# A change to a kernel

A Trainium2 kernel in raw Bass. Each change is traced through the code before it is run; then its result is given, and at the end why.

## The inputs

The reference program's inputs, by name, type and shape:

~~~text
x: float32 [50000, 128]
src: int32 [25000]
dst: int32 [25000]
edge_attr_128: float32 [25000, 128]
edge_attr_16: float32 [25000, 16]
edge_attr_4: float32 [25000, 4]
edge_type_5: int32 [25000]
node_vec1: float32 [50000, 1]
L0_gnn_W: float32 [4, 128, 128]
L0_gnn_We: float32 [4, 128, 128]
L0_gnn_att_src: float32 [4, 128]
L0_gnn_att_dst: float32 [4, 128]
L0_gnn_att_edge: float32 [4, 128]
L0_gnn_bias: float32 [4, 128]
L0_gnn_ln_gamma: float32 [4, 128]
L0_gnn_ln_beta: float32 [4, 128]
L1_gnn_relvecs: float32 [3, 5, 128]
L1_gnn_lin_w: float32 [3, 128, 128]
L1_gnn_lin_b: float32 [3, 128]
L1_gnn_ln_w: float32 [3, 128]
L1_gnn_ln_b: float32 [3, 128]
L2_gnn_Ws0: float32 [128, 128]
L2_gnn_Wn0: float32 [128, 128]
L2_gnn_b0: float32 [128]
L2_gnn_Ws1: float32 [128, 128]
L2_gnn_Wn1: float32 [128, 128]
L2_gnn_b1: float32 [128]
L2_gnn_Ws2: float32 [128, 128]
L2_gnn_Wn2: float32 [128, 128]
L2_gnn_b2: float32 [128]
L3_gnn_W_sc0: float32 [32, 32]
L3_gnn_W_sc1: float32 [32, 32]
L3_gnn_W_l10: float32 [32, 32]
L3_gnn_W_l11: float32 [32, 32]
L3_gnn_W_mlp1: float32 [16, 64]
L3_gnn_W_mlp2: float32 [64, 128]
L3_gnn_W_l2a: float32 [32, 32]
L3_gnn_W_l2b: float32 [32, 32]
L3_gnn_W_l2c: float32 [32, 32]
L3_gnn_W_l2d: float32 [32, 32]
L3_gnn_A0: float32 [32, 1]
L3_gnn_A1: float32 [32, 1]
~~~

## The kernel

This version passes the check below. Parts that the changes do not touch are left out, as marked.

~~~python
from contextlib import ExitStack
import concourse.bass as bass
from concourse import mybir
F32 = mybir.dt.float32
U8 = mybir.dt.uint8
I32 = mybir.dt.int32
U32 = mybir.dt.uint32
ALU = mybir.AluOpType
ACT = mybir.ActivationFunctionType
AX_X = mybir.AxisListType.X
P = 128
D = 128
KT = 4
BLOCK = P * KT
# ... lines 15 to 19 left out
TW = 132
# ... lines 21 to 24 left out
REC = 32
# ... lines 26 to 33 left out
        self.eng, self.sem, self.base, self.per, self.k = eng, sem, i * per, per, 0
# ... lines 35 to 48 left out
        self.n, self.i, self.m, self.s2, self.s4, self.t4 = n, i, m, m % 2, m % 4, i + m // 4
class Pass:
# ... lines 51 to 58 left out
    def sb(self, name, shape, dt=F32):
        return self.ctx.enter_context(self.nc.sbuf_tensor(f"{self.name}_{name}", shape, dt))
    def ps(self, name, banks=1):
        return self.ctx.enter_context(self.nc.psum_tensor(f"{self.name}_{name}", [P, 512] if banks == 1 else [P, banks, 512], F32))
    def sem(self, name):
        self.owned.append(self.nc.alloc_semaphore(f"{self.name}_{name}"))
        return self.owned[-1]
# ... lines 66 to 69 left out
def spread(ap, n):
    return ap.unsqueeze(1).to_broadcast([ap.shape[0], n, ap.shape[1]])
def fan(ap, n):
    return ap.unsqueeze(2).to_broadcast([ap.shape[0], ap.shape[1], n])
def backward(ap):
    (ps, pn), (fs, fn) = ap.ap
    return bass.AP(ap.tensor, ap.offset + fs * (fn - 1), [[ps, pn], [-fs, fn]])
def done(eng, sem, b, back=0):
    if not isinstance(b.n, int) or b.n >= back:
        eng.wait_ge(sem, b.n + (1 - back))
def landed(eng, sems, b, back=0, each=16):
    if not isinstance(b.n, int) or b.n >= back:
        eng.wait_ge(sems[b.s4], (b.t4 + (1 if back == 0 else 0)) * each)
# ... lines 83 to 109 left out
        self.kn = kn
# ... lines 111 to 119 left out
        kn, a, ld = self.kn, self.kn.a, self.ld
# ... lines 121 to 144 left out
        kn, W, Wt, brow, ln, mean, beta_mean, bfan = self.kn, self.W, self.Wt, self.brow, self.ln, self.mean, self.beta_mean, self.bfan
        Wg, cg = kn.Wg, kn.cg
        st = Chain(v, self.ch, 0, 40)
# ... lines 148 to 174 left out
class PlainConstants:
    N_LD = 15 + 1 + 3 + 2
    def __init__(self, kn, q):
        self.kn = kn
        self.br, self.lw, self.bb, self.B = (q.sb(n, [P, 3, D]) for n in ("br", "lw", "bb", "B"))
        self.nbb, self.tc = q.sb("nbb", [P, 2, D]), q.sb("tc", [P, 2, D])
# ... lines 181 to 185 left out
        kn, a, ld = self.kn, self.kn.a, self.ld
# ... lines 187 to 199 left out
        kn = self.kn
# ... lines 201 to 207 left out
    def vector(self, v):
        kn, br, lw, bb, B, nbb, tc, b2, m, bn, mv, rs = (self.kn, self.br, self.lw, self.bb, self.B, self.nbb, self.tc, self.b2, self.m, self.bn,
                                                         self.mv, self.rs)
        st = Chain(v, self.ch, 0, 100)
# ... lines 212 to 250 left out
class Kernel:
# ... lines 252 to 256 left out
        self.NP = self.NBLK * BLOCK
# ... lines 258 to 269 left out
    def slot_at(self, ap, base, n, f0=0, f1=None):
        v = ap[base:base + self.ND, f0:f1 if f1 else ap.shape[1]]
        return v.rearrange("(b p k) d -> b p k d", p=P, k=KT)[bass.ds(n, 1)].rearrange("b p k d -> (b p) k d")
    def build(self):
        nc, C, K, NP, ND, HALF, KG = self.nc, self.C, self.K, self.NP, self.ND, self.HALF, self.KG
# ... lines 275 to 281 left out
        self.n0 = self.dram("n0_rows", (NP + ND, D))
# ... lines 283 to 285 left out
        self.st = [self.dram(f"sage_rows{l}", (NP + ND, D)) for l in range(3)]
        self.hTs = [self.dram(f"sage_slots_t{l}", (KG, P, BLOCK)) for l in range(3)]
# ... lines 288 to 290 left out
        with ExitStack() as ctx:
            def keep(name, shape, dt=F32):
                return ctx.enter_context(nc.sbuf_tensor(name, shape, dt))
# ... lines 294 to 306 left out
            with ExitStack() as gat:
# ... lines 308 to 329 left out
                self.H = gat.enter_context(nc.sbuf_tensor("H", [P, K, T0W], F32))
                self.lt = gat.enter_context(nc.sbuf_tensor("logit_terms", [P, 2, K], F32))
                self.pw = gat.enter_context(nc.sbuf_tensor("pw", [P, K], F32))
# ... lines 333 to 389 left out
    def records(self):
        a, C, G, K, NP, rec_s, ident = self.a, self.C, self.G, self.K, self.NP, self.rec_s, self.ident
        ND = self.ND
        NJ = NP // P
        with Pass(self.nc, "rec") as q:
# ... lines 395 to 417 left out
            def _(sp):
# ... lines 419 to 427 left out
                def store(b):
                    sp.wait_ge(recr, 1)
                    done(sp, dk, b)
                    rows = self.rec_d.rearrange("(g k p) w -> g p k w", k=KT, p=P)[bass.ds(b.n, 1)].rearrange("g p k w -> (g p) k w")
# ... lines 432 to 529 left out
    def order(self):
        a, C, G, ident, rec_d = self.a, self.C, self.G, self.ident, self.rec_d
        moved = self.dram("records_moved", (C * P, REC))
        with Pass(self.nc, "order") as q:
# ... lines 534 to 540 left out
            before = q.sb("before", [P, BLOCK])
# ... lines 542 to 614 left out
    def graph(self):
        K, KG, HALF, ND, ident, rec_s = self.K, self.KG, self.HALF, self.ND, self.ident, self.rec_s
        RW = P + 2
        with Pass(self.nc, "graph") as q:
            rl = q.sb("rl", [HALF, 2, RW, REC])
            d = q.sb("d", [HALF, 2, RW])
            before = q.sb("before", [HALF, 2, P], U8)
# ... lines 622 to 638 left out
            pr, pc = q.ps("rows", 4), q.ps("cols")
# ... lines 640 to 644 left out
            pt, pa, pc_ = pr[:, 0, :], pr[:, 1, :], pr[:, 2, :]
# ... lines 646 to 656 left out
            def _(sp):
                for g in range(2):
                    rows = bass.AP(rec_s.tensor, rec_s.offset + g * HALF * P * REC, [[P * REC, HALF], [1, RW * REC]])
                    sp.dma_start(rl[:, g, :, :].rearrange("r m w -> r (m w)"), rows).then_inc(ld, 16)
                sp.wait_ge(sbr, 1)
                sp.dma_start(by_row(self.same_d), before[:, :, :]).then_inc(sbst, 16)
# ... lines 663 to 718 left out
            def _(v):
# ... lines 720 to 727 left out
                v.tensor_tensor(before[:, :, :], own, prv, ALU.is_equal).then_inc(sbr, 1)
# ... lines 729 to 817 left out
    def dense0(self):
        a, K, NP, NBLK, ident = self.a, self.K, self.NP, self.NBLK, self.ident
        FULL = GB + TW
        with Pass(self.nc, "x") as q:
# ... lines 822 to 827 left out
            xin, stored = q.sems("rows_in", 4), q.sems("stored", 4)
# ... lines 829 to 832 left out
            def _(sp):
# ... lines 834 to 836 left out
                def store(b):
                    done(sp, xm, b)
                    sp.dma_start(self.dense_at(self.t0w, b.n, 0, FULL), row[:, b.s4]).then_inc(stored[b.s4], 16)
                sp.dma_start(na[:, :], a["node_vec1"]).then_inc(nin, 16)
                times(sp, [(load, 0), (store, 4)], NBLK)
                for j in range(4):
                    sp.wait_ge(stored[j], len(range(j, NBLK, 4)) * 16)
# ... lines 844 to 864 left out
            def _(act):
                def keep(b):
                    done(act, tr, b)
                    done(act, mm_, b, 2)
                    act.activation(xT[:, b.s2, :], pT[b.s2][:, :], ACT.Copy).then_inc(tk, 1)
# ... lines 870 to 887 left out
    def end_norm(self, q):
# ... lines 889 to 891 left out
        gr, va, bs, ag, s2, rr2, gate, nb, nm = (q.sem(n) for n in ("gamma_done", "x_added", "stats_made", "aggregated", "deviation2_ready",
                                                                 "scale2_ready", "gate", "shift_ready", "normed"))
        return e, xin, gr, va, bs, ag, s2, rr2, gate, nb, nm
    def end_steps(self, parts, y_of, rr, y_ready, r_ready, x_at, stored, gamma_row):
        e, xin, gr, va, bs, ag, s2, rr2, gate, nb, nm = parts
# ... lines 897 to 901 left out
        def gamma(v):
            def step(b):
# ... lines 904 to 911 left out
                last.then_inc(gr, 1)
# ... lines 913 to 952 left out
        def norm(act):
# ... lines 954 to 963 left out
    def soft(self, l):
        K, HALF, ident, H = self.K, self.HALF, self.ident, self.H
# ... lines 966 to 1042 left out
    def slots(self, l):
        K, KG, NP, ND, ident, H, HALF = self.K, self.KG, self.NP, self.ND, self.ident, self.H, self.HALF
        end = l == 3
        with Pass(self.nc, f"d{l}") as q:
# ... lines 1047 to 1051 left out
            ve, sd, rr = (q.sb(n, [P, 4, KT]) for n in ("ve", "sd", "rr"))
            pT = [q.ps(f"T{j}") for j in range(2)]
            pS = q.ps("S")
            hin, stored = q.sems("rows_in", 4), q.sems("stored", 4)
            ow, um, tr, scn, sq, ssm, vr, sdm, rrd = (q.sem(n) for n in ("own_weighed", "weighed", "turned", "summed", "squares_made", "squares_summed",
                                                                        "variance_ready", "deviation_ready", "scale_ready"))
            if end:
                pY = [q.ps(f"Y{j}") for j in range(2)]
                xx, vv, n0 = q.sb("xx", [P, 4, KT, D]), q.sb("vv", [P, 4, KT, D]), q.sb("n0", [P, 4, KT, D])
# ... lines 1061 to 1063 left out
            else:
                res = q.sb("res", [P, 4, KT, TW])
# ... lines 1066 to 1072 left out
            pt = q.ps("total_p")
# ... lines 1074 to 1078 left out
            def _(sp):
                def load(b):
                    done(sp, um, b, 4)
                    sp.dma_start(hs[:, b.s4], self.slot_at(here, base, b.n, f0, f0 + D)).then_inc(hin[b.s4], 16)
                def store(b):
                    if end:
                        done(sp, nm, b)
                        sp.dma_start(self.slot_at(self.n0, NP, b.n), n0[:, b.s4]).then_inc(stored[b.s4], 16)
                    else:
                        done(sp, om, b)
                        sp.dma_start(self.slot_at(self.tab[l + 1], NP, b.n), res[:, b.s4]).then_inc(stored[b.s4], 16)
                def load_x(b):
                    done(sp, sq2, b, 4)
                    sp.dma_start(xx[:, b.s4], self.slot_at(self.d0, 0, b.n, XB, XB + D)).then_inc(xin[b.s4], 16)
                times(sp, [(load, 0), (store, 12), (load_x, 5)] if end else [(load, 0), (store, 11)], KG)
                for j in range(4):
                    sp.wait_ge(stored[j], len(range(j, KG, 4)) * 16)
            @block.tensor
            def _(pe):
# ... lines 1098 to 1115 left out
                def rows(b):
# ... lines 1117 to 1144 left out
            def _(act):
# ... lines 1146 to 1150 left out
                def square(b):
                    done(act, scn, b)
                    done(act, ssm, b, 2)
                    act.activation(sqT[:, b.s2, :], yT[:, b.s4, :], ACT.Square, scale=D ** -0.5).then_inc(sq, 1)
                def deviation(b):
# ... lines 1156 to 1166 left out
                def heads(b):
                    done(act, om, b)
                    act.activation(self.asad[:, bass.ds(b.n * KT, KT), :], res[:, b.s4, :, AS:AD + 1], ACT.Copy).then_inc(ac, 1)
# ... lines 1170 to 1182 left out
            def _(v):
# ... lines 1184 to 1209 left out
                def weigh(b):
# ... lines 1211 to 1215 left out
                    last.then_inc(um, 1)
                def run_sums(b):
# ... lines 1218 to 1222 left out
                    v.tensor_tensor_scan(yT[:, b.s4, :], self.same[:, bass.ds(b.n * BLOCK, BLOCK)], pT[b.s2][:, :],
                                         0.0 if first else yT[:, (b.m - 1) % 4, BLOCK - 1:BLOCK], ALU.mult, ALU.add).then_inc(scn, 1)
                def variance(b):
                    done(v, ssm, b)
                    done(v, sdm, b, 4)
                    v.tensor_tensor(ve[:, b.s4, :], pS[:, 0:KT], self.te2[:, bass.ds(b.n * KT, KT)], ALU.add).then_inc(vr, 1)
                def scale(b):
                    done(v, sdm, b)
                    done(v, va if end else rsc, b, 4)
                    v.reciprocal(rr[:, b.s4, :], sd[:, b.s4, :]).then_inc(rrd, 1)
                def out(b):
                    done(v, rsc, b)
                    v.tensor_tensor(res[:, b.s4], res[:, b.s4], spread(self.cg[:, l + 1, :], KT), ALU.add).then_inc(om, 1)
# ... lines 1236 to 1247 left out
                def norm(b):
                    done(v, rr2, b)
                    landed(v, stored, b, 4)
                    v.tensor_tensor(n0[:, b.s4], vv[:, b.s4], fan(r2[:, b.s4, :], D), ALU.mult).then_inc(nm, 1)
# ... lines 1252 to 1255 left out
    def plain_tiles(self):
        keep = self.keep
        self.cvec = keep("cvec", [P, D])
        self.Ws, self.Wn = keep("Ws", [P, 3, D]), keep("Wn", [P, 3, D])
        self.sb = keep("sage_b", [P, 3])
        self.Wl = keep("Wl", [P, 2 * D])
        self.nak = keep("nak", [P, self.NBLK * KT])
    def constants(self, relation):
        a, K, NP, ND, nc, keep = self.a, self.K, self.NP, self.ND, self.nc, self.keep
# ... lines 1265 to 1267 left out
        self.Wr, self.br, self.lw = short("Wr", [P, 3, D]), short("br", [P, 3, D]), short("lw", [P, 3, D])
        self.nbb, self.bb2 = short("nbb", [P, 2, D]), short("bb2", [P, D])
        self.relv = short("relv", [8, 3, D])
        self.idx2 = short("idx2", [P, K], U32)
        with Pass(nc, "const") as q:
# ... lines 1273 to 1276 left out
            pn = q.sb("pn", [P, 2])
# ... lines 1278 to 1283 left out
            def _(sp):
                sp.dma_start(self.Wr[:, :, :], a[L1 + "lin_w"].rearrange("l i o -> i l o")).then_inc(ld, 16)
                for l in range(3):
                    sp.dma_start(self.br[:, l, :], a[L1 + "lin_b"][l].partition_broadcast(P)).then_inc(ld, 16)
                    sp.dma_start(self.lw[:, l, :], a[L1 + "ln_w"][l].partition_broadcast(P)).then_inc(ld, 16)
# ... lines 1289 to 1296 left out
            def _(pool):
                pool.iota(pn[:, 0:1], [[1, 1]], base=ND, channel_multiplier=1, allow_small_or_imprecise_dtypes=True)
                pool.iota(pn[:, 1:2], [[1, 1]], base=ND, channel_multiplier=1, allow_small_or_imprecise_dtypes=True).then_inc(ir, 1)
            @block.vector
            def _(v):
                st = Chain(v, ch, 0, 100)
                v.wait_ge(ir, 1)
                st.run(v.tensor_scalar(pn[:, 0:1], pn[:, 0:1], -1.0, None, ALU.mult))
                st.run(v.tensor_copy(fx[:, 0, :], self.idx[:, :]))
                st.run(v.tensor_scalar(fx[:, 0, :], fx[:, 0, :], float(-NP), None, ALU.add))
                st.run(v.tensor_scalar(fx[:, 1, :], fx[:, 0, :], 0.0, None, ALU.is_ge))
                st.run(v.tensor_scalar(fx[:, 0, :], fx[:, 0, :], pn[:, 0:1], None, ALU.add))
                st.run(v.tensor_tensor(fx[:, 0, :], fx[:, 0, :], fx[:, 1, :], ALU.mult))
                st.run(v.tensor_scalar(fx[:, 0, :], fx[:, 0, :], pn[:, 1:2], None, ALU.add))
# ... lines 1311 to 1314 left out
                def centre(x, to):
                    st.run(v.tensor_reduce(to, x, AX_X, ALU.add))
                    st.run(v.tensor_scalar(to, to, -1.0 / D, None, ALU.mult))
                    return fan(to, D)
                for w, o in ((self.Wr, 0), (self.br, 3)):
# ... lines 1320 to 1323 left out
                st.run(v.tensor_tensor(self.Wo[:, :, 0:D], self.Wo[:, :, 0:D], centre(self.Wo[:, :, 0:D], m[:, 9:11]), ALU.add))
                for l in range(2):
                    v.tensor_scalar(self.nbb[:, l, :], bb[:, l, :], -1.0, None, ALU.mult)
                    st.run(v.tensor_tensor(self.relv[:, l + 1, :], self.relv[:, l + 1, :], bb8[:, l, :], ALU.add))
class Stream:
    def sync(self, sp):
        return []
    def stores_landed(self, sp):
        pass
    def gpsimd(self, pool):
        pass
    def tensor(self, pe):
        return []
    def scalar(self, act):
        return []
    def vector(self, v):
        return []
    def last_tensor(self, pe):
        pass
    def last_vector(self, v):
        pass
def all_landed(eng, sems, n):
    r = len(sems)
    for j in range(r):
        eng.wait_ge(sems[j], len(range(j, n, r)) * 16)
def run_scan(v, kn, b, out, before, rows):
    first = isinstance(b.n, int) and b.n == 0
    return v.tensor_tensor_scan(out, kn.same[:, bass.ds(b.n * BLOCK, BLOCK)], rows, 0.0 if first else before, ALU.mult, ALU.add)
class RelSlots(Stream):
    def __init__(self, kn, q, l):
        self.kn, self.l, self.last = kn, l, l == 2
# ... lines 1355 to 1369 stand in the diff
        (self.mtm, self.mtk, self.scn, self.wm, self.shd, self.yn, self.ym, self.sq, self.sdm, self.rrd) = (
            q.sem(n) for n in ("messages_made", "messages_kept", "summed", "product_made", "shares_ready", "next_bias_added", "mixed",
                               "squares_made", "deviation_ready", "scale_ready"))
        if self.last:
# ... lines 1374 to 1383 stand in the diff
                q.sem(n) for n in ("store_gate", "x_beta", "out_turned", "out_kept", "rows_made", "rows_kept"))
        else:
            self.u = q.sb("u", [P, 4, KT, D])
            self.un, self.um = q.sem("normed"), q.sem("result_ready")
    def sync(self, sp):
        kn, l = self.kn, self.l
        def load(b):
            done(sp, self.mtm, b, self.Y)
            sp.dma_start(self.oh[:, b.m % self.Y, :], kn.oh_d[:, bass.ds(b.n * BLOCK, BLOCK)]).then_inc(self.ohin[b.s4], 16)
        def load_prev(b):
            done(sp, self.ym, b, 4)
            sp.dma_start(self.prev[:, b.s4], kn.slot_at(kn.ry[l - 1], 0, b.n)).then_inc(self.pin[b.s4], 16)
        def load_x(b):
            done(sp, self.parts[3], b, 4)
            sp.dma_start(self.parts[0]["xx"][:, b.s4], kn.slot_at(kn.n0, kn.NP, b.n)).then_inc(self.parts[1][b.s4], 16)
        def store_y(b):
            done(sp, self.yn, b)
            sp.dma_start(kn.slot_at(kn.ry[l], 0, b.n), self.yb[:, b.s4]).then_inc(self.ystored[b.s4], 16)
        def store(b):
            done(sp, self.um, b)
            sp.dma_start(kn.slot_at(kn.rt[l + 1], 0, b.n), self.u[:, b.s4]).then_inc(self.stored[b.s4], 16)
# ... lines 1405 to 1414 stand in the diff
        for s in (self.tstored, self.rstored) if self.last else (self.stored, self.ystored):
            all_landed(sp, s, self.kn.KG)
    def gpsimd(self, pool):
        kn, l = self.kn, self.l
        table, index, n = (kn.n0, kn.idx, kn.NP + kn.ND) if l == 0 else (kn.rt[l], kn.idx2, kn.ND + P)
        bound = pool.to_reg(n - 1)
        for g in range(kn.KG):
            if g >= 4:
                pool.wait_ge(self.mtm, g - 3)
            for k in range(KT):
                c = g * KT + k
                pool.indirect_dma_start(self.G[:, g % 4, k, :], None, table, bass.IndirectOffsetOnAxis(index[:, c:c + 1], 0),
                                        bounds_check=bound, oob_is_err=False).then_inc(self.gin[g % 4], 16)
    def tensor(self, pe):
        kn, l = self.kn, self.l
# ... lines 1430 to 1439 stand in the diff
                mm = pe.matmul(pt[:, k * P:(k + 1) * P], self.G[:, b.s4, k, :], share, start=False, stop=(k == KT - 1))
# ... lines 1441 to 1449 stand in the diff
            done(pe, self.ntk, b, 1)
            for k in range(KT):
                mm = pe.transpose(self.pn[:, k * P:(k + 1) * P], self.nrm[:, b.s2, k, :], kn.ident[:, :])
            mm.then_inc(self.ntr, 1)
        def rows(b):
# ... lines 1455 to 1475 stand in the diff
            done(act, self.rrd, b, 4)
            act.activation(self.sd[:, b.s4, :], self.ss[:, b.s4, :], ACT.Sqrt, bias=kn.eps_c[:, 0:1]).then_inc(self.sdm, 1)
        def norm(b):
            done(act, self.ntr, b, 2)
# ... lines 1480 to 1535 stand in the diff
            v.tensor_tensor(xx, xx, spread(kn.bb2[:, :], KT), ALU.add).then_inc(self.xb, 1)
        def add_x(b):
            done(v, self.xb, b)
            self.e["add_x"](v)(b)
        if self.last:
# ... lines 1541 to 1547 stand in the diff
        self.G = q.sb("G", [P, 4, KT, D])
        self.hT = q.sb("hT", [P, 4, BLOCK])
        self.R = R = 2 if self.last else 4
        self.agT = q.sb("agT", [P, 2, BLOCK])
        self.sT = q.sb("sT", [P, 4, BLOCK])
        self.zT = q.sb("zT", [P, R, BLOCK])
        self.res = q.sb("res", [P, 4, KT, D])
        self.pt = [q.ps(f"t{j}") for j in range(2)]
        self.po = [q.ps(f"o{j}") for j in range(2 if self.last else 1)]
        self.gin, self.hin, self.stored, self.tstored = (q.sems(n, 4) for n in ("rows_in", "own_in", "stored", "turned_stored"))
        (self.tr, self.scn, self.shd, self.ownm, self.zm, self.tk, self.rm, self.rk) = (
            q.sem(n) for n in ("turned", "summed", "shares_ready", "own_made", "mixed", "result_kept", "rows_made", "rows_kept"))
        if self.last:
            self.n1 = q.sb("n1", [P, 4, BLOCK])
            self.sqT = q.sb("sqT", [P, 2, BLOCK])
            self.nz = q.sb("nz", [P, 2, KT, D])
            self.base = q.sb("base", [P, 4, KT, D])
            self.sd, self.rr, self.na = (q.sb(n, [P, 4, KT]) for n in ("sd", "rr", "na"))
            self.pS, self.py, self.pr = q.ps("S"), q.ps("y"), q.ps("r", 2)
            self.nin = q.sems("n1_in", 4)
            self.bstored = q.sems("base_stored", 4)
            self.zo, self.sq, self.ssm, self.sdm, self.rrd, self.nar, self.yr, self.nzk, self.bm = (
                q.sem(n) for n in ("own_added", "squares_made", "squares_summed", "deviation_ready", "scale_ready", "attr_ready", "turned_back", "normed", "base_ready"))
        else:
            self.pr = q.ps("r")
    def sync(self, sp):
        kn, l = self.kn, self.l
        def load(b):
            done(sp, self.ownm, b, 4)
            sp.dma_start(self.hT[:, b.s4, :], kn.hTs[l][bass.ds(b.n, 1)].rearrange("b p n -> (b p) n")).then_inc(self.hin[b.s4], 16)
        def load_n1(b):
            done(sp, self.zm, b, 4)
            sp.dma_start(self.n1[:, b.s4, :], kn.hTs[0][bass.ds(b.n, 1)].rearrange("b p n -> (b p) n")).then_inc(self.nin[b.s4], 16)
        def store_turned(b):
            done(sp, self.tk, b)
            sp.dma_start(kn.hTs[l + 1][bass.ds(b.n, 1)].rearrange("b p n -> (b p) n"), self.zT[:, b.m % self.R, :]).then_inc(self.tstored[b.s4], 16)
        def store(b):
            done(sp, self.rk, b)
            sp.dma_start(kn.slot_at(kn.f if self.last else kn.st[l + 1], kn.NP, b.n), self.res[:, b.s4]).then_inc(self.stored[b.s4], 16)
        def store_base(b):
            done(sp, self.bm, b)
            sp.dma_start(kn.slot_at(kn.based, 0, b.n), self.base[:, b.s4]).then_inc(self.bstored[b.s4], 16)
        return ([(load, 0)] + ([(load_n1, 1), (store_base, 8), (store, 8)] if self.last else [(store_turned, 5), (store, 6)]))
    def stores_landed(self, sp):
        for s in (self.stored, self.bstored if self.last else self.tstored):
            all_landed(sp, s, self.kn.KG)
    def gpsimd(self, pool):
        kn = self.kn
        bound = pool.to_reg(kn.NP + kn.ND - 1)
# ... lines 1597 to 1603 left out
    def tensor(self, pe):
        kn, l = self.kn, self.l
        def turn(b):
            landed(pe, self.gin, b, 0, 16 * KT)
            done(pe, self.scn, b, 2)
            for k in range(KT):
                share = kn.shares[:, bass.ds(b.n * KT + k, 1), :].rearrange("p o n -> p (o n)")
                mm = pe.matmul(self.pt[b.s2][:, k * P:(k + 1) * P], self.G[:, b.s4, k, :], share, start=True, stop=True)
            mm.then_inc(self.tr, 1)
        def own(b):
            landed(pe, self.hin, b)
            done(pe, self.zo if self.last else self.zm, b, len(self.po))
            pe.matmul(self.po[b.m % len(self.po)][:, :], kn.Ws[:, l, :], self.hT[:, b.s4, :], start=True, stop=True).then_inc(self.ownm, 1)
        def rows(b):
            done(pe, self.tk, b)
            done(pe, self.rk, b, 1)
            if self.last:
                done(pe, self.bm, b, 1)
            for k in range(KT):
                zT = self.zT[:, b.m % self.R, k * P:(k + 1) * P]
                if self.last:
                    for h in range(2):
                        mm = pe.matmul(self.pr[:, h, k * D:(k + 1) * D], zT, kn.Wl[:, h * D:(h + 1) * D], start=True, stop=True)
                else:
                    mm = pe.matmul(self.pr[:, k * D:(k + 1) * D], zT, kn.Wn[:, l + 1, :], start=True, stop=True)
            mm.then_inc(self.rm, 1)
        def sum_squares(b):
            done(pe, self.sq, b)
# ... lines 1632 to 1635 left out
        def turn_back(b):
            done(pe, self.tk, b)
            done(pe, self.nzk, b, 1)
            for k in range(KT):
                mm = pe.transpose(self.py[:, k * P:(k + 1) * P], self.zT[:, b.m % self.R, k * P:(k + 1) * P], kn.ident[:, :])
# ... lines 1641 to 1644 left out
    def scalar(self, act):
        kn, l = self.kn, self.l
        def keep(b):
# ... lines 1648 to 1654 left out
            act.activation(self.zT[:, b.m % self.R, :], self.sT[:, b.s4, :], ACT.Identity if self.last else ACT.Relu, bias=kn.sb[:, l:l + 1]).then_inc(self.tk, 1)
        def keep_rows(b):
            done(act, self.rm, b)
            landed(act, self.stored, b, 4)
            act.activation(self.res[:, b.s4].rearrange("p k d -> p (k d)"), self.pr[:, :], ACT.Copy).then_inc(self.rk, 1)
        def square(b):
            done(act, self.tk, b)
            done(act, self.ssm, b, 2)
            act.activation(self.sqT[:, b.s2, :], self.zT[:, b.m % self.R, :], ACT.Square, scale=D ** -0.5).then_inc(self.sq, 1)
        def deviation(b):
# ... lines 1665 to 1674 left out
        def features(b):
# ... lines 1676 to 1680 left out
            last.then_inc(self.rk, 1)
# ... lines 1682 to 1684 left out
    def vector(self, v):
        kn, l = self.kn, self.l
        def run_sums(b):
# ... lines 1688 to 1690 left out
            run_scan(v, kn, b, self.agT[:, b.s2, :], self.agT[:, (b.m - 1) % 2, BLOCK - 1:BLOCK], self.pt[b.s2][:, :]).then_inc(self.scn, 1)
        def add_own(b):
# ... lines 1693 to 1695 left out
            v.tensor_tensor(self.sT[:, b.s4, :], self.agT[:, b.s2, :], self.po[b.m % len(self.po)][:, :], ALU.add).then_inc(self.zo if self.last else self.zm, 1)
# ... lines 1697 to 1700 left out
        def scale(b):
            done(v, self.sdm, b)
            done(v, self.nzk, b, 4)
            v.reciprocal(self.rr[:, b.s4, :], self.sd[:, b.s4, :]).then_inc(self.rrd, 1)
        def attr(b):
# ... lines 1706 to 1708 left out
            v.tensor_tensor(self.na[:, b.s4, :], self.rr[:, b.s4, :], kn.nakD[:, bass.ds(b.n * KT, KT)], ALU.mult).then_inc(self.nar, 1)
# ... lines 1710 to 1720 left out
class PathSlots(Stream):
    def __init__(self, kn, q):
        self.kn = kn
# ... lines 1724 to 1732 left out
        self.agT = q.sb("agT", [P, 2, 2, BLOCK])
# ... lines 1734 to 1736 left out
        self.junk = q.sb("junk", [P, KT, D])
        self.ss, self.sd, self.rr = (q.sb(n, [P, 4, KT]) for n in ("ss", "sd", "rr"))
        self.pt = q.ps("t", 2)
        self.pw = q.ps("w", 2)
        self.pl, self.ph, self.pu = q.ps("l"), q.ps("h"), q.ps("u", 2)
        self.gin, self.stored = q.sems("rows_in", 4), q.sems("placed", 4)
        self.zeroed, self.cst, self.lin, self.bin_ = q.sem("weights_zeroed"), q.sem("constants"), q.sem("records_in"), q.sems("base_in", 4)
        self.rp = q.sem("records_picked")
        (self.lr, self.lk, self.hm, self.hk, self.um, self.uk) = (
            q.sem(n) for n in ("lengths_turned", "lengths_kept", "hidden_made", "hidden_kept", "weights_made", "weights_kept"))
        (self.a1, self.a2, self.a3, self.mm, self.tr, self.scn, self.wm, self.alm, self.vm, self.sq, self.sdm, self.rrd, self.om) = (
            q.sem(n) for n in ("products_ready", "scalars_ready", "dots_ready", "messages_ready", "turned", "summed", "product_made", "alpha_ready",
                               "mixed", "squares_made", "deviation_ready", "scale_ready", "result_ready"))
    def sync(self, sp):
        kn = self.kn
# ... lines 1752 to 1758 left out
        def load_base(b):
            done(sp, self.vm, b, 4)
            sp.dma_start(self.base[:, b.s4], kn.slot_at(kn.based, 0, b.n)).then_inc(self.bin_[b.s4], 16)
        return [(load_base, 3)]
    def gpsimd(self, pool):
        kn = self.kn
# ... lines 1765 to 1767 left out
        def place(g):
            pool.wait_ge(self.om, g + 1)
            for k in range(KT):
                c = g * KT + k
                pool.indirect_dma_start(kn.out, bass.IndirectOffsetOnAxis(kn.put_i[:, c:c + 1], 0), self.v[:, g % 4, k, :], None,
                                        bounds_check=bound_o, oob_is_err=False).then_inc(self.stored[g % 4], 16)
# ... lines 1774 to 1784 left out
        for j in range(4):
            pool.wait_ge(self.stored[j], len(range(j, kn.KG, 4)) * 16 * KT)
    def tensor(self, pe):
        kn = self.kn
        pe.wait_ge(self.cst, 16 * (KT + 1))
        def turn_lengths(b):
            done(pe, self.rp, b)
            done(pe, self.lk, b, 1)
            pe.transpose(self.pl[0:KT * REC, 0:P], self.rec[:, b.s4].rearrange("p k w -> p (k w)"), kn.ident[:, :]).then_inc(self.lr, 1)
# ... lines 1794 to 1799 left out
        def weights(b):
# ... lines 1801 to 1804 left out
            mm.then_inc(self.um, 1)
# ... lines 1806 to 1821 left out
    def scalar(self, act):
        kn = self.kn
# ... lines 1824 to 1826 left out
        def keep_lengths(b):
            done(act, self.lr, b)
            done(act, self.hm, b, 2)
            act.activation(self.lT[:, b.s2, :], self.pl[0:KT * REC, 0:P], ACT.Copy).then_inc(self.lk, 1)
        def keep_hidden(b):
            done(act, self.hm, b)
            done(act, self.um, b, 2)
            act.activation(self.hs[:, b.s2, :], self.ph[0:64, :], ACT.Silu, scale=0.25).then_inc(self.hk, 1)
# ... lines 1835 to 1842 left out
        def square(b):
# ... lines 1844 to 1848 left out
            last.then_inc(self.sq, 1)
        def deviation(b):
            done(act, self.sq, b)
            done(act, self.rrd, b, 4)
            act.activation(self.sd[:, b.s4, :], self.ss[:, b.s4, :], ACT.Sqrt, bias=kn.eps_c[:, 0:1]).then_inc(self.sdm, 1)
        return [(keep_hidden, 2), (square, 7), (deviation, 8), (keep_weights, 2), (keep_lengths, 1)]
    def vector(self, v):
        kn = self.kn
# ... lines 1857 to 1860 left out
        def pick(b):
            done(v, self.lr, b, 4)
            done(v, self.mm, b, 4)
            v.tensor_copy(self.rec[:, b.s4, :, 0:PATH], self.recs[:, bass.ds(b.n * KT, KT), :]).then_inc(self.rp, 1)
        def products(b):
# ... lines 1866 to 1869 left out
            v.tensor_tensor(self.t3[:, :, :].rearrange("p k (u m) -> p k u m", m=3), self.G[:, bass.ds(b.n * KT, KT), MUL:].rearrange("p k (u m) -> p k u m", m=3), sh, ALU.mult).then_inc(self.a1, 1)
        def scalars(b):
            done(v, self.mm, b, 1)
            v.tensor_tensor(self.g0[:, :, :], self.G[:, bass.ds(b.n * KT, KT), 0:MUL], self.w[:, b.s2, :, MUL:2 * MUL], ALU.mult).then_inc(self.a2, 1)
# ... lines 1874 to 1885 left out
        def run_sums(b):
# ... lines 1887 to 1891 left out
            last.then_inc(self.scn, 1)
        def alpha(b):
            done(v, self.wm, b)
            done(v, self.vm, b, 2)
            v.tensor_tensor(self.al[:, b.s2, :].rearrange("p (h k) -> p h k", h=2), self.pw[:, :, D:2 * (D + 1):D + 1],
                            kn.kk[:, bass.ds(b.n * KT, KT)].rearrange("p (h k) -> p h k", h=2), ALU.mult).then_inc(self.alm, 1)
        def mix(b):
# ... lines 1899 to 1906 left out
        def scale(b):
            done(v, self.sdm, b)
            v.reciprocal(self.rr[:, b.s4, :], self.sd[:, b.s4, :]).then_inc(self.rrd, 1)
        def norm(b):
            done(v, self.rrd, b)
            v.tensor_tensor(self.v[:, b.s4], self.v[:, b.s4], fan(self.rr[:, b.s4, :], D), ALU.mult).then_inc(self.om, 1)
        return [(run_sums, 5), (alpha, 6), (scale, 8), (mix, 6), (norm, 8), (products, 3), (scalars, 3), (dots, 3), (messages, 3), (pick, 0)]
class Logits:
    def __init__(self, kn, q, l, banks=None):
        self.kn, self.l = kn, l
# ... lines 1917 to 1927 left out
    def tensor(self, pe):
        kn, HALF, ident, pA, pB = self.kn, self.kn.HALF, self.kn.ident, self.pA, self.pB
# ... lines 1930 to 1947 left out
        kn, K, HALF, pA, pB = self.kn, self.kn.K, self.kn.HALF, self.pA, self.pB
        flat = lambda ap: ap.rearrange("r g p -> r (g p)")
        lt, ends, crow, ccol, adm, erow = self.lt, self.ends, self.crow, self.ccol, self.adm, self.erow
        st = Chain(v, self.ch, 0, 20)
# ... lines 1952 to 1972 left out
def gather_rows(kn, pool, got, table, index, rows, width, before=()):
# ... lines 1974 to 1985 left out
class FirstRows(Stream):
    def __init__(self, kn, q):
        self.kn = kn
# ... lines 1989 to 1993 left out
    def sync(self, sp):
        kn, dg = self.kn, self.dg
        self.logits.sync(sp)
        def store_slots(g):
            sp.wait_ge(self.dgot[g.s4], (g.t4 + 1) * 16 * KT)
            sp.sem_inc(self.gate, 1)
            sp.dma_start(kn.slot_at(kn.d0, 0, g.n), dg[:, g.s4]).then_inc(self.dput[g.s4], 16)
        return [(store_slots, 1, kn.KG)]
    def scalar(self, act):
        kn, dg = self.kn, self.dg
        def keep_heads(g):
            act.wait_ge(self.dgot[g.s4], (g.t4 + 1) * 16 * KT)
            act.activation(kn.asad[:, bass.ds(g.n * KT, KT), :], dg[:, g.s4, :, GB + AS:GB + AD + 1], ACT.Copy).then_inc(self.heads_kept, 1)
            act.activation(kn.naD[:, bass.ds(g.n * KT, KT)], dg[:, g.s4, :, NA], ACT.Copy).then_inc(self.attr_kept, 1)
        return [(keep_heads, 2, kn.KG)]
    def gpsimd(self, pool):
        kn = self.kn
# ... lines 2011 to 2034 left out
        self.kn, self.l = kn, l
# ... lines 2036 to 2041 left out
        kn = self.kn
# ... lines 2043 to 2051 left out
class PlainLayers(Stream):
    GAP = 2
    WORK = ((3, 4), (2, 2), (1, 0))
    def __init__(self, kn, q):
        self.kn = kn
        self.hx = q.sb("hx", [P, 4, KT, D])
        self.res = {l: q.sb(f"res{l}", [P, 4, KT, TW]) for l in (1, 2, 3)}
        self.sqr = {l: q.sb(f"sq{l}", [P, KT, D]) for l in (1, 2, 3)}
        self.hT = {l: q.sb(f"hT{l}", [P, 2, BLOCK]) for l in (1, 2, 3)}
        self.ss, self.sd, self.rr = ({l: q.sb(f"{n}{l}", [P, 4, KT]) for l in (1, 2, 3)} for n in ("ss", "sd", "rr"))
# ... lines 2062 to 2064 left out
        self.stored = {l: q.sems(f"stored{l}_", 4) for l in (1, 2, 3)}
        self.tr, self.tk, self.pm, self.om, self.sq, self.sm, self.sdm, self.rrd = (
            {l: q.sem(f"{n}{l}") for l in (1, 2, 3)} for n in ("turned", "turned_kept", "product_made", "result_ready", "squares_made", "sums_ready",
                                                               "deviation_ready", "scale_ready"))
# ... lines 2069 to 2098 left out
    def sync(self, sp):
        kn = self.kn
# ... lines 2101 to 2104 left out
        def store(b, l, j):
            done(sp, self.om[l], b)
            sp.dma_start(kn.dense_at(kn.tab[l], b.n), self.res[l][:, b.s4]).then_inc(self.stored[l][b.s4], 16)
# ... lines 2108 to 2112 left out
        kn = self.kn
# ... lines 2114 to 2128 left out
    def scalar(self, act):
        kn = self.kn
        def square(b, l, j):
# ... lines 2132 to 2140 left out
            last.then_inc(self.sq[l], 1)
        def deviation(b, l, j):
            done(act, self.sq[1] if l == 1 else self.sm[l], b)
            done(act, self.rrd[l], b, 4)
            act.activation(self.sd[l][:, b.s4, :], self.ss[l][:, b.s4, :], ACT.Sqrt, bias=kn.eps_c[:, 0:1]).then_inc(self.sdm[l], 1)
        def keep(b, l, j):
            done(act, self.tr[l], b)
            done(act, self.pm[l], b, 2)
            act.activation(self.hT[l][:, b.s2, :], self.pT[self.bank(b, j)][:, :], ACT.Copy).then_inc(self.tk[l], 1)
        squares, keeps = self.each(square), self.each(keep)
        return self.each(deviation, 1) + [s for pair in zip(squares, keeps) for s in pair] + self.ends()
    def vector(self, v):
        kn = self.kn
        def sums(b, l, j):
            if l > 1:
                done(v, self.sq[l], b)
                done(v, self.sdm[l], b, 4)
                v.tensor_reduce(self.ss[l][:, b.s4, :], self.sqr[l][:, :, :], AX_X, ALU.add).then_inc(self.sm[l], 1)
        def scale(b, l, j):
            done(v, self.sdm[l], b)
            done(v, self.om[l], b, 4)
            v.reciprocal(self.rr[l][:, b.s4, :], self.sd[l][:, b.s4, :]).then_inc(self.rrd[l], 1)
# ... lines 2163 to 2175 left out
class Plain(Stream):
    def __init__(self, kn, q, lo, n):
        self.kn, self.lo, self.n = kn, lo, n
        t = lambda name, ring: q.sb(f"pl_{name}", [P, ring, KT, D])
        self.hx, self.xx, self.n0, self.u = t("h", 4), t("x", 4), t("n0", 4), t("u", 2)
        self.sq3, self.squ = (q.sb(f"pl_{name}", [P, KT, D]) for name in ("sq3", "squ"))
        self.nT, self.h1, self.h2, self.zT = (q.sb(f"pl_{name}", [P, r, BLOCK]) for name, r in (("nT", 4), ("h1", 2), ("h2", 2), ("zT", 2)))
        self.st = [t(f"s{j}", 2) for j in range(3)]
# ... lines 2184 to 2186 left out
        self.pt = [q.ps(f"pl_p_t{j}") for j in range(2)]
# ... lines 2188 to 2201 left out
    def rows(self, ap, b, f0=0, f1=None):
# ... lines 2203 to 2206 left out
    def sync(self, sp):
        kn = self.kn
        def load(b):
            done(sp, self.on_added_x, b, 4)
            sp.dma_start(self.hx[:, b.s4], self.rows(kn.tab[3], b, 0, D)).then_inc(self.hin[b.s4], 16)
        def load_x(b):
            done(sp, self.on_normed, b, 4)
            sp.dma_start(self.xx[:, b.s4], self.rows(kn.t0w, b, XB, XB + D)).then_inc(self.xin[b.s4], 16)
        def store_n0(b):
            done(sp, self.on_normed, b)
            sp.dma_start(self.rows(kn.n0, b), self.n0[:, b.s4]).then_inc(self.nst[b.s4], 16)
        def store_rows(j):
            def step(b):
                done(sp, self.rows_kept[j], b)
                sp.dma_start(self.rows(kn.st[j], b), self.st[j][:, b.s2]).then_inc(self.sst[j][b.s2], 16)
# ... lines 2222 to 2230 left out
    def tensor(self, pe):
        kn = self.kn
# ... lines 2233 to 2246 left out
        def hidden1(b):
            done(pe, self.on_n1_kept, b)
            done(pe, self.on_kept_h1, b, 1)
            pe.matmul(self.ph1[:, :], kn.Ws[:, 0, :], self.nT[:, b.s4, :], start=True, stop=True).then_inc(self.on_made1, 1)
# ... lines 2251 to 2267 left out
    def scalar(self, act):
        kn, eps = self.kn, self.kn.eps_c[:, 0:1]
        def square3(b):
            landed(act, self.hin, b)
            done(act, self.on_sums3, b, 1)
            act.activation(self.sq3[:, :, :], self.hx[:, b.s4], ACT.Square, scale=D ** -0.5).then_inc(self.on_squares3, 1)
# ... lines 2274 to 2281 left out
        def norm(b):
# ... lines 2283 to 2320 left out
        kn = self.kn
# ... lines 2322 to 2380 left out
class PlainEnd(Stream):
    def __init__(self, kn, q, lo, n):
        self.kn, self.lo, self.n = kn, lo, n
# ... lines 2384 to 2400 left out
    def rows(self, ap, b):
        return self.kn.dense_at(ap, b.n + self.lo)
    def sync(self, sp):
        kn = self.kn
# ... lines 2405 to 2419 left out
        kn = self.kn
# ... lines 2421 to 2437 left out
        kn, eps = self.kn, self.kn.eps_c[:, 0:1]
# ... lines 2439 to 2470 left out
        kn = self.kn
# ... lines 2472 to 2509 left out
def kernel(**inputs):
# ... lines 2511 to 2515 left out
    N, E = t["x"].shape[0], t["src"].shape[0]
    C = -(-E // BLOCK) * KT
    NP = -(-N // BLOCK) * BLOCK
# ... lines 2519 to 2522 left out
    def rows(v, n):
# ... lines 2524 to 2578 left out
~~~

## The check

Each version is built for the chip and then run in the instruction-level simulator with its race detector on. The run must end, and the outputs must be finite and agree with the reference within bounds. A version can fail by a data race, a semaphore race, a deadlock, NaN or inf, wrong values, a read of memory that it has not written, or a refusal by the build. The simulator fills memory that was never written with NaN and refuses most reads of bytes that still belong to an earlier tile.

## Change 1, to the kernel above

~~~diff
--- before.py
+++ after.py
@@ -1355,15 +1355,13 @@
         self.G = q.sb("G", [P, 4, KT, D])
         self.Y = 2 if self.last else 4
         self.oh = q.sb("oh", [8, self.Y, BLOCK])
-        self.mT = q.sb("mT", [P, 2, BLOCK])
         self.agT = q.sb("agT", [P, self.Y, BLOCK])
-        self.y = q.sb("y", [P, self.Y, KT, D])
         self.yb = q.sb("yb", [P, 4, KT, D]) if l < 2 else None
         self.prev = q.sb("prev", [P, 4, KT, D]) if l else None
         self.junk = q.sb("junk", [P, KT, D])
         self.ss, self.sd, self.rr = (q.sb(n, [P, 4, KT]) for n in ("ss", "sd", "rr"))
-        self.pt = [q.ps(f"t{j}") for j in range(2)]
-        self.pw = [q.ps(f"w{j}") for j in range(2)]
+        self.pt = [q.ps(f"t{j}") for j in range(2 if self.last else 4)]
+        self.pw = [q.ps(f"w{j}") for j in range(4)]
         self.gin, self.ohin, self.pin = (q.sems(n, 4) for n in ("rows_in", "kinds_in", "before_in"))
         if l < 2:
             self.stored, self.ystored = q.sems("stored", 4), q.sems("y_stored", 4)
@@ -1374,10 +1372,10 @@
             self.parts = kn.end_norm(q)
             self.nrm = self.parts[0]["o"] = q.sb("nrm", [P, 2, KT, D])
             self.gr, self.nm = self.parts[2], self.parts[-1]
-            self.e = kn.end_steps(self.parts, lambda b, k: self.y[:, b.m % self.Y, k, :], self.rr, self.ym, self.rrd, lambda n: kn.slot_at(kn.n0, kn.NP, n), None,
+            self.e = kn.end_steps(self.parts, lambda b, k: self.pw[b.s4][:, k * P:(k + 1) * P], self.rr, self.ym, self.rrd, lambda n: kn.slot_at(kn.n0, kn.NP, n), None,
                                   kn.lw[:, 2, :])
-            self.nT = q.sb("nT", [P, 2, BLOCK])
-            self.res = q.sb("res", [P, 2, KT, D])
+            self.nT = q.sb("nT", [P, 4, BLOCK])
+            self.res = q.sb("res", [P, 4, KT, D])
             self.pn, self.pr = q.ps("nt"), q.ps("r")
             self.tstored, self.rstored = q.sems("turned_stored", 4), q.sems("rows_stored", 4)
             self.gate, self.xb, self.ntr, self.ntk, self.rm, self.rk = (
@@ -1405,10 +1403,10 @@
         def store_nT(b):
             done(sp, self.ntk, b)
             sp.sem_inc(self.gate, 1)
-            sp.dma_start(kn.hTs[0][bass.ds(b.n, 1)].rearrange("b p n -> (b p) n"), self.nT[:, b.s2, :]).then_inc(self.tstored[b.s4], 16)
+            sp.dma_start(kn.hTs[0][bass.ds(b.n, 1)].rearrange("b p n -> (b p) n"), self.nT[:, b.s4, :]).then_inc(self.tstored[b.s4], 16)
         def store_rows(b):
             done(sp, self.rk, b)
-            sp.dma_start(kn.slot_at(kn.st[0], kn.NP, b.n), self.res[:, b.s2]).then_inc(self.rstored[b.s4], 16)
+            sp.dma_start(kn.slot_at(kn.st[0], kn.NP, b.n), self.res[:, b.s4]).then_inc(self.rstored[b.s4], 16)
         return ([(load, 0)] + ([(load_prev, 2)] if l else []) + ([(load_x, 5), (store_nT, 11), (store_rows, 12)] if self.last else
                                                                [(store_y, 8), (store, 10)]))
     def stores_landed(self, sp):
@@ -1430,10 +1428,10 @@
         def messages(b):
             landed(pe, self.ohin, b)
             landed(pe, self.gin, b, 0, 16 * KT)
-            done(pe, self.mtk, b, 2)
+            done(pe, self.scn, b, len(self.pt))
             if l == 0:
                 done(pe, self.shd, b)
-            pt = self.pt[b.s2]
+            pt = self.pt[b.m % len(self.pt)]
             pe.matmul(pt[:, :], kn.relv[:, l, :], self.oh[:, b.m % self.Y, :], start=True, stop=False)
             for k in range(KT):
                 share = kn.shares[:, bass.ds(b.n * KT + k, 1), :].rearrange("p o n -> p (o n)")
@@ -1441,9 +1439,9 @@
             mm.then_inc(self.mtm, 1)
         def product(b):
             done(pe, self.scn, b)
-            done(pe, self.ym, b, 2)
-            for k in range(KT):
-                mm = pe.matmul(self.pw[b.s2][:, k * P:(k + 1) * P], self.agT[:, b.m % self.Y, k * P:(k + 1) * P], kn.Wr[:, l, :], start=True, stop=True)
+            done(pe, self.gr if self.last else self.um, b, 4)
+            for k in range(KT):
+                mm = pe.matmul(self.pw[b.s4][:, k * P:(k + 1) * P], self.agT[:, b.m % self.Y, k * P:(k + 1) * P], kn.Wr[:, l, :], start=True, stop=True)
             mm.then_inc(self.wm, 1)
         def turn(b):
             done(pe, self.nm, b)
@@ -1455,21 +1453,26 @@
             done(pe, self.ntk, b)
             done(pe, self.rk, b, 1)
             for k in range(KT):
-                mm = pe.matmul(self.pr[:, k * P:(k + 1) * P], self.nT[:, b.s2, k * P:(k + 1) * P], kn.Wn[:, 0, :], start=True, stop=True)
+                mm = pe.matmul(self.pr[:, k * P:(k + 1) * P], self.nT[:, b.s4, k * P:(k + 1) * P], kn.Wn[:, 0, :], start=True, stop=True)
             mm.then_inc(self.rm, 1)
         return [(product, 3)] + ([(turn, 9), (rows, 10)] if self.last else []) + [(messages, 1)]
     def scalar(self, act):
         kn, l = self.kn, self.l
+        def spread_shares(b):
+            for k in range(KT):
+                c = bass.ds(b.n * KT + k, 1)
+                last = act.activation(kn.shares[:, c, :].rearrange("p o n -> p (o n)"), kn.ident[:, :], ACT.Copy, scale=kn.shareD[:, c])
+            last.then_inc(self.shd, 1)
         def relu(b):
             done(act, self.mtm, b)
-            done(act, self.scn, b, 2)
-            act.activation(self.mT[:, b.s2, :], self.pt[b.s2][:, :], ACT.Relu).then_inc(self.mtk, 1)
+            pt = self.pt[b.m % len(self.pt)]
+            act.activation(pt[:, :], pt[:, :], ACT.Relu).then_inc(self.mtk, 1)
         def square(b):
             done(act, self.ym, b)
             done(act, self.sdm, b, 4)
             done(act, self.sq, b, 1)
             for k in range(KT):
-                last = act.activation(self.junk[:, k, :], self.y[:, b.m % self.Y, k, :], ACT.Square, scale=D ** -0.5, accum_out=self.ss[:, b.s4, k:k + 1])
+                last = act.activation(self.junk[:, k, :], self.pw[b.s4][:, k * P:(k + 1) * P], ACT.Square, scale=D ** -0.5, accum_out=self.ss[:, b.s4, k:k + 1])
             last.then_inc(self.sq, 1)
         def deviation(b):
             done(act, self.sq, b)
@@ -1480,56 +1483,53 @@
             self.e["norm"](act)(b)
         def keep_turned(b):
             done(act, self.ntr, b)
-            done(act, self.rm, b, 2)
-            if not isinstance(b.n, int) or b.n >= 2:
-                act.wait_ge(self.tstored[(b.m + 2) % 4], (b.i + (b.m - 2) // 4 + 1) * 16)
-            act.activation(self.nT[:, b.s2, :], self.pn[:, :], ACT.Copy).then_inc(self.ntk, 1)
+            done(act, self.rm, b, 4)
+            landed(act, self.tstored, b, 4)
+            act.activation(self.nT[:, b.s4, :], self.pn[:, :], ACT.Copy).then_inc(self.ntk, 1)
         def keep_rows(b):
             done(act, self.rm, b)
-            if not isinstance(b.n, int) or b.n >= 2:
-                act.wait_ge(self.rstored[(b.m + 2) % 4], (b.i + (b.m - 2) // 4 + 1) * 16)
-            act.activation(self.res[:, b.s2].rearrange("p k d -> p (k d)"), self.pr[:, :], ACT.Copy).then_inc(self.rk, 1)
+            landed(act, self.rstored, b, 4)
+            act.activation(self.res[:, b.s4].rearrange("p k d -> p (k d)"), self.pr[:, :], ACT.Copy).then_inc(self.rk, 1)
         if self.last:
             return [(deviation, 5), (self.e["deviation2"](act), 7), (keep_turned, 9), (square, 4), (keep_rows, 10), (norm, 8), (relu, 1)]
-        return [(deviation, 5), (square, 4), (relu, 1)]
+        return ([] if l else [(spread_shares, 0)]) + [(deviation, 5), (square, 4), (relu, 1)]
     def vector(self, v):
         kn, l = self.kn, self.l
         def run_sums(b):
             done(v, self.mtk, b)
             done(v, self.scn, b, 1)
             done(v, self.wm, b, self.Y)
-            run_scan(v, kn, b, self.agT[:, b.m % self.Y, :], self.agT[:, (b.m - 1) % self.Y, BLOCK - 1:BLOCK], self.mT[:, b.s2, :]).then_inc(self.scn, 1)
-        def spread_shares(b):
-            c = bass.ds(b.n * KT, KT)
-            v.tensor_tensor(kn.shares[:, c, :], spread(kn.ident[:, :], KT), fan(kn.shareD[:, c], P), ALU.mult).then_inc(self.shd, 1)
+            run_scan(v, kn, b, self.agT[:, b.m % self.Y, :], self.agT[:, (b.m - 1) % self.Y, BLOCK - 1:BLOCK], self.pt[b.m % len(self.pt)][:, :]).then_inc(self.scn, 1)
         def mix(b):
             done(v, self.wm, b)
-            done(v, self.sq, b, self.Y)
             if l:
                 landed(v, self.pin, b)
-            done(v, self.gr if self.last else self.un, b, self.Y)
+            pw = self.pw[b.s4]
             before = self.prev[:, b.s4].rearrange("p k d -> p (k d)") if l else spread(kn.br[:, 0, :], KT)
             if l:
-                v.tensor_tensor(self.y[:, b.m % self.Y].rearrange("p k d -> p (k d)"), self.pw[b.s2][:, :], before, ALU.add).then_inc(self.ym, 1)
+                v.tensor_tensor(pw[:, :], pw[:, :], before, ALU.add).then_inc(self.ym, 1)
             else:
-                v.tensor_tensor(self.y[:, b.m % self.Y], self.pw[b.s2][:, :].rearrange("p (k d) -> p k d", k=KT), before, ALU.add).then_inc(self.ym, 1)
+                rows = pw[:, :].rearrange("p (k d) -> p k d", k=KT)
+                v.tensor_tensor(rows, rows, before, ALU.add).then_inc(self.ym, 1)
         def next_bias(b):
             done(v, self.ym, b)
             landed(v, self.ystored, b, 4)
-            v.tensor_tensor(self.yb[:, b.s4], self.y[:, b.m % self.Y], spread(kn.br[:, l + 1, :], KT), ALU.add).then_inc(self.yn, 1)
+            v.tensor_tensor(self.yb[:, b.s4], self.pw[b.s4][:, :].rearrange("p (k d) -> p k d", k=KT), spread(kn.br[:, l + 1, :], KT), ALU.add).then_inc(self.yn, 1)
         def scale(b):
             done(v, self.sdm, b)
             done(v, self.gr if self.last else self.un, b, 4)
             v.reciprocal(self.rr[:, b.s4, :], self.sd[:, b.s4, :]).then_inc(self.rrd, 1)
         def norm(b):
             done(v, self.rrd, b)
-            landed(v, self.stored, b, 4)
-            for k in range(KT):
-                last = v.scalar_tensor_tensor(self.u[:, b.s4, k, :], self.y[:, b.m % self.Y, k, :], self.rr[:, b.s4, k:k + 1], kn.lw[:, l, :], ALU.mult, ALU.mult)
+            done(v, self.yn, b)
+            for k in range(KT):
+                y = self.pw[b.s4][:, k * P:(k + 1) * P]
+                last = v.scalar_tensor_tensor(y, y, self.rr[:, b.s4, k:k + 1], kn.lw[:, l, :], ALU.mult, ALU.mult)
             last.then_inc(self.un, 1)
         def cut(b):
             done(v, self.un, b)
-            v.tensor_tensor(self.u[:, b.s4], self.u[:, b.s4], spread(kn.nbb[:, l, :], KT), ALU.max).then_inc(self.um, 1)
+            landed(v, self.stored, b, 4)
+            v.tensor_tensor(self.u[:, b.s4], self.pw[b.s4][:, :].rearrange("p (k d) -> p k d", k=KT), spread(kn.nbb[:, l, :], KT), ALU.max).then_inc(self.um, 1)
         def x_beta(b):
             landed(v, self.parts[1], b)
             xx = self.parts[0]["xx"][:, b.s4]
@@ -1541,7 +1541,7 @@
             e = self.e
             return [(e["aggregate"](v), 7), (mix, 4), (e["scale2"](v), 8), (run_sums, 2), (e["shift"](v), 8), (add_x, 6), (scale, 5), (x_beta, 5),
                     (e["gamma"](v), 5), (e["stats"](v), 6)]
-        return ([] if l else [(spread_shares, 0)]) + [(cut, 6), (mix, 4), (run_sums, 2), (next_bias, 4), (scale, 5), (norm, 5)]
+        return [(cut, 6), (mix, 4), (run_sums, 2), (next_bias, 4), (scale, 5), (norm, 5)]
 class SageSlots(Stream):
     def __init__(self, kn, q, l):
         self.kn, self.l, self.last = kn, l, l == 2
~~~

### Trace

1. Hunks, in order.
- Allocation: `mT` and `y` go. `pt` becomes 2 banks (last layer) or 4. `pw` becomes 4 banks.
- `end_steps` gets `y_of` pointing at `pw[b.s4]` in PSUM. `nT` and `res` grow to 4 slots.
- `store_nT`, `store_rows`, `rows`: slot `b.s2` becomes `b.s4`.
- `messages`: waits `scn` back `len(pt)` instead of `mtk` back 2, bank `b.m % len(pt)`.
- `product`: waits `gr`/`um` back 4, writes `pw[b.s4]`.
- ScalarE: `spread_shares` moves here, `relu` works in place on `pt` and loses its `scn` wait, `square` reads `pw`, `keep_turned` and `keep_rows` use back-4 waits.
- VectorE: `run_sums` reads `pt`, `mix` and `norm` work in place on `pw`, `next_bias` and `cut` read `pw`, the `stored` wait moves from `norm` to `cut`.

2. PSUM space. Each `q.ps(name)` is `[P, 512]` fp32, one bank of eight. Layers 0 and 1: 4 + 4 = 8 banks. Layer 2: 2 + 4 + `pn` + `pr` = 8 banks, where the old version took 6. `SageSlots` takes 8 banks alone on its last layer (2 + 2 + 1 + 1 + 2), so single streams can fill PSUM. Whether another stream or `end_norm` takes a bank in the same pass sits in left-out lines. The printed total fits exactly.

3. SBUF space, per partition. Layer 2 frees `mT` (4096 B) and `y` (2 × 2048 = 4096 B), and adds 4096 B each to `nT` and `res`: net zero. Layers 0 and 1 free 4096 + 8192 B. No growth.

4. The `pt` ring. Can `messages` overwrite a bank still in use? For 4 banks, n = 4 writes `pt[0]` after `scn >= 1`, the scan of block 0. That scan waited `mtk >= 1`, the relu of block 0. For 2 banks, n = 2 waits `scn >= 1` for `pt[0]`, and n = 7 waits `scn >= 6` (block 5, `pt[1]`). `relu(b)` waits `mtm`, `run_sums(b)` waits `mtk`. The chain PE write, ACT in place, DVE read, PE write is closed, and the dropped `scn` wait only guarded `mT`. The scan has one PSUM tensor input, `rows`; `kn.same` and the carry are in SBUF. The relu's write leaves the written-bits alone, and the next group begins with `start=True` over all 512 columns.

5. Deadlock on the new waits. Offsets: `messages` 1 needs `scn` of block n−2 (offset 2, tick n). `product` 3 needs `um` of block n−4 (offset 6, tick n+2) or `gr` (offset 5, tick n+1). All lie on earlier ticks. `norm(b)` waits `yn` of block b, issued at offset 4, one tick earlier on the same engine. No cycle.

6. Reuse of `pw` by PE. Layers 0 and 1: `product(4)` waits `um >= 1`, `cut(0)`, which waited `un`. `norm(0)` waited `yn` and `rrd`, and `rrd` follows `sdm`, which follows `sq`. All users of block 0's bank are finished. Layer 2: `product(4)` waits `gr >= 1`. The old `mix` guarded `y` with `gr` and `sq`. `gamma` receives `self.rrd` as `r_ready`, but its body is left out.

7. `mix` lost its `sq` and `un`/`gr` waits. It now writes only `pw[b.s4]`, after `wm` for block b, and step 6 orders that product behind all older users. Operand legality: `tensor_tensor(pw, pw, before)` has one PSUM input and an fp32 write. `scalar_tensor_tensor(y, y, rr, lw)` has one PSUM input. Its four k pieces are disjoint columns. `rr` reuse is still guarded by `un` back 4 in `scale`.

8. `u`. `cut` is now its only writer, and it carries `landed(v, self.stored, b, 4)`: n = 4 has `t4` = 1, so it waits `stored[0] >= 16`, the store of block 0. Data order holds. `store` has offset 10, so block 0's store is issued at tick 10 and `cut(4)` also at tick 10. The store needs only `um >= 1` and SP steps that wait on work of earlier ticks, so it proceeds.

9. `nT` and `res`. `keep_turned(4)` waits `rm >= 1` and `tstored[0] >= 16` before rewriting slot 0. `keep_rows(4)` waits `rstored[0] >= 16`. Readers use the same `b.s4`. Closed.

10. `spread_shares` on ScalarE. Each k writes `ident * shareD[:, c]` into a disjoint `shares` column, the same values as before. `shd` fires on the last activation, and the Trainium skill, "PSUM — Partial Sum Buffer", gives ScalarE's queue as strict FIFO. The function holds no wait. `ident` and `shareD` come from left-out code, and `shareD` is not written in this class. Whether the builder takes a pointer `scale` with `ACT.Copy`, and with a register offset inside the loop, the printed lines do not settle.

11. Two engines on one `pw` bank, layers 0 and 1. After `mix(b)` raises `ym`, two instructions read `pw[b.s4]`. `square(b)` on ScalarE waits `ym` (b), `sdm` (b−4), `sq` (b−1). `next_bias(b)` on VectorE waits `ym` (b) and `ystored` back 4. Does anything order one after the other? `next_bias` has no `sq` wait and `square` has no `yn` wait. For block 0 both need only `ym >= 1`, and both have offset 4. VectorE issues `mix(0)`, a scan, then `next_bias(0)`, a 512-column read of the whole bank on 128 partitions. ScalarE issues four 128-column squares on that bank from the moment `ym` reaches 1. In the old code both read SBUF `y`, where two reads need no order. Now both are in one bank and all four quadrants. The Trainium skill, "PSUM — Partial Sum Buffer", states that two engines on one bank and quadrant at once raise the collision error, ScalarE read against VectorE read included, and that colliding readers get wrong data. The new `done(v, self.yn, b)` orders only `norm` behind `next_bias`. The pair stays unordered for every block.

12. Same question on layer 2. There is no `next_bias`. `gamma` reads `pw` through `y_of`, and its waits are in left-out lines.

13. Weighing. Rings, space, operands and data hazards close on printed lines, except for the doubts of steps 2, 6, 10 and 12. The build could refuse on banks or on the Copy with a pointer scale, but neither follows from the printed code. The one open fault is step 11: `square(b)` and `next_bias(b)` read the same PSUM bank from two engines with no semaphore between them, first at block 0 of layer 0. The missing order is present on every schedule, though both accesses are reads. The forecast is a data race of the PSUM bank-conflict kind.

Verdict before the run: it fails with a data race (chance of passing: 30 in 100).

### Result

The version failed with a data race.

~~~text
PsumBankConflict: PSUM bank conflict (core 0): DVE READ(r0_w0) and the earlier Activation READ(r0_w0) both use PSUM bank 4, partitions 0-31, and nothing orders them: the earlier instruction is Activation instruction #5137 and engine DVE is only synchronized with Activation instructions through #5129.
Prior Instruction I-24059 : ACT Activation out=[dt.float32@r0_junk_set+384:[[512, 128], [1, 128]], dt.float32@r0_ss_set+3:[[16, 128], [1, 1]]] in=[dt.float32@r0_w0_set+384:[[512, 128], [1, 128]], 0, 0.08838834764831845, 0] func=ActivationFunctionType.Square  update:S[r0_squares_made]++1
Current Instruction I-24530 : DVE TensorTensor wait:S[r0_mixed]>=1 out=[dt.float32@r0_yb_set:[[2048, 128], [1, 512]]] in=[dt.float32@r0_w0_set:[[512, 128], [1, 512]], dt.float32@br_set+128:[[384, 128], [0, 4], [1, 128]]] op=AluOpType.add  update:S[r0_next_bias_added]++1
~~~

## Trying a fix

Step 11 found this fault. `r0` is layer 0 and `r0_w0` is block 0's `pw`, PSUM bank 4. Activation #5137 is the k = 3 `square`; the DVE TensorTensor is `next_bias`, waiting only `r0_mixed>=1`. `next_bias` needs `sq` of its block, because DVE is synchronized only through #5129.

~~~diff
--- before.py
+++ after.py
@@ -1514,4 +1514,5 @@
         def next_bias(b):
             done(v, self.ym, b)
+            done(v, self.sq, b)
             landed(v, self.ystored, b, 4)
             v.tensor_tensor(self.yb[:, b.s4], self.pw[b.s4][:, :].rearrange("p (k d) -> p k d", k=KT), spread(kn.br[:, l + 1, :], KT), ALU.add).then_inc(self.yn, 1)
~~~

All four squares of a block now precede `next_bias`, in layers 0 and 1. `square(b)` needs `mix(b)`, issued before `next_bias(b)`, and otherwise older blocks, so no cycle appears. `norm` stays behind both readers. Banks and bytes are unchanged. In layer 2, `gamma` likely waits `rrd`, which follows `sq`. The remaining risk is a fault hidden in later layers, whose `end_steps` bodies are left out; passing is more likely than not. Chance of passing: 84 in 100.

The patched version passed the check.

The pass confirms that one wait on `sq` in `next_bias` orders the two readers; the patched version was not run on a chip. The patch cures the fault and keeps the whole change. It gives up the overlap of the squares with `next_bias` in layers 0 and 1, and leaves `done(v, self.ym, b)` implied by the new wait. The forecast's word on `gamma` and `rrd` was a guess at left-out lines, marked likely.

## Why change 1 failed

The deciding rule comes from the Trainium skill, "PSUM — Partial Sum Buffer": two engines on one bank and quadrant at once collide, read against read included. Before the change both readers took the SBUF tile `y`, which has no such rule, so a shared wait on `ym` was enough.

A run on a chip would be harmed whenever the two reads overlap in time: that page reports an error status and mostly wrong data for colliding readers.

The trace in hindsight. Step 11 decided it, and its reading holds. Steps 2, 6, 10 and 12 rested on left-out lines and said so. The run reached the simulator, so the build accepted the bank count of step 2 and the pointer `scale` of step 10. The patched version keeps the moved `spread_shares`, the waits of `product` and the last layer's step list, and it passed with outputs within bounds. The doubts of steps 6, 10 and 12 therefore raised nothing in the check. The trace named no second fault, and none showed.

To carry over. When a change moves a shared intermediate from SBUF into PSUM, list every engine that touches each bank and quadrant, and check that each pair of accesses from two engines to the same bank and quadrant is ordered, by one semaphore wait or a chain of them, read against read included. Two readers that wait only on the same producer are not ordered with each other.
